# A change to a kernel

A Trainium2 kernel in raw Bass. Each change is traced through the code before it is run; then its result is given, and at the end why.

## The inputs

The reference program's inputs, by name, type and shape:

~~~text
x: float32 [64, 32, 256]
cond_2048: float32 [64, 256]
L0_cond_ada_w: float32 [256, 1536]
L0_cond_ada_b: float32 [1536]
L0_cond_qkv_w: float32 [256, 6144]
L0_cond_qkv_b: float32 [6144]
L0_cond_out_w: float32 [2048, 256]
L0_cond_out_b: float32 [256]
L0_cond_ffn_w1: float32 [256, 1024]
L0_cond_ffn_b1: float32 [1024]
L0_cond_ffn_w2: float32 [1024, 256]
L0_cond_ffn_b2: float32 [256]
L1_cond_W_ih: float32 [256, 768]
L1_cond_W_hh: float32 [256, 768]
L1_cond_b_ih: float32 [768]
L1_cond_b_hh: float32 [768]
L2_cond_rms_weight: float32 [256]
L2_cond_Wk: float32 [256, 256]
L2_cond_Wo: float32 [256, 256]
L2_cond_ln_gamma: float32 [256]
L2_cond_ln_beta: float32 [256]
L3_cond_coupling: float32 [256, 256]
L3_cond_bias: float32 [256]
~~~

## The kernel

This version passes the check below. Parts that the changes do not touch are left out, as marked.

~~~python
import numpy as np
import concourse.bass as bass
from concourse import mybir
F32 = mybir.dt.float32
F32R = mybir.dt.float32r
BF16 = mybir.dt.bfloat16
ACT = mybir.ActivationFunctionType
ALU = mybir.AluOpType
AX = mybir.AxisListType
P = 128
B, T, D = 64, 32, 256
KC = D // P
TOK = B * T
NG = 4
GT = TOK // NG
GB = B // NG
NT = GT // P
BT = P // T
HEADS, DH = 16, 128
NU = 4
HU = HEADS // NU
INNER = HEADS * DH
MLP = 4 * D
MC = MLP // P
NBLK, BLK = 8, T // 8
DT, EPSILON, ALPHA, BETA, CLAMP = 0.01, 0.08, 0.7, 0.8, 20.0
LN_EPS = 1e-6
A_P = EPSILON * DT / 2
WARM_GRU, WARM_RK = 28, 16
VEC = {}
_at = 0
for _name, _n in (("ada_b", 12), ("qkv_b", 48), ("out_b", 2), ("ffn_b1", 8), ("ffn_b2", 2), ("b_ih", 6),
                  ("b_hh", 6), ("rms_w", 2), ("ln_gamma", 2), ("ln_beta", 2), ("l3_bias", 2)):
    VEC[_name] = _at
    _at += _n
NVEC = _at
SHIFT1, SCALE1, GATE1, SHIFT2, SCALE2, GATE2 = range(6)
SOFT = ("max", "sub", "sum", "recip", "norm", "tr0", "tr1", "tr2", "tr3")
GATE = ("gate0", "add0", "gate1", "add1")
GRU_DVE = ("pre_r", "r_bias", "n_base", "pre_z", "r_hn", "pre_n", "z_h", "zc_n", "h")
GRU_ACT = ("r", "z", "zc", "n")
GRU_PE = ("r", "z", "hn")
RK_ACT = ("tanh", "square")
RK_DVE = ("Z1", "w1", "B1", "M1", "e2", "q2",
          "Z2", "w2", "B2", "M2", "e3", "q3",
          "Z3", "w3", "R", "B3", "M3", "e4", "q4",
          "Z4", "S3", "w4", "B4", "S4", "p_raw", "q_raw", "q", "p", "e1")
RK_POOL = ("Ea", "Eb", "h_row", "R1", "R1t", "d_row", "S1", "S1b", "g_row", "S2")
POOL_DVE = ("score_vec", "wo_sum", "wqr", "keys0", "keys1", "wo_mean", "wo_c", "rms_inv", "score", "score_max", "score_sub",
            "sum", "recip", "att_mul0", "att_sum0", "att0", "att_mul1", "att_sum1", "att1")
RK_START = 3
def at(step, events, name):
    return step * len(events) + events.index(name) + 1
def build(nc, xT, cond, ada_w, qkv_w, out_w, ffn_w1, ffn_w2, w_ih, w_hh, wk, wo, coup, vecs, out):
    from contextlib import ExitStack
    ctx = ExitStack()
    base = (nc.sbuf_base + 127) // 128 * 128
    end = nc.sbuf_usable_end
    KB = 1024
    def place(name, shape, dtype, offset):
        size = (int(np.prod(shape[1:])) * (2 if dtype == BF16 else 4) + 31) // 32 * 32
        assert offset + size <= end, (name, offset + size, end)
        return nc.alloc_sbuf_tensor_at(name, shape, dtype, offset=offset), offset + size
    def row(at_, *tiles):
        made = []
        for name, shape, dtype in tiles:
            t, at_ = place(name, shape, dtype, at_)
            made.append(t)
        return (*made, at_)
    with ctx:
        x_all, ada, vec, cnd, ones, eps_t, gb, idle, perm = row(
            base, ("x_all", [P, KC, TOK], F32), ("ada", [P, 12, B], F32), ("vec", [P, NVEC], F32),
            ("cnd", [P, KC, B], F32), ("ones", [P, P], F32),
            ("eps_t", [P, 8], F32), ("gb", [P, 8], F32), ("idle", [P, P], BF16))
# ... lines 75 to 91 left out
        (xtb, xtb_end) = row(a_w, ("xtb", [P, KC, T + 1, B], F32))
        (xorig, fc, fsq, frs, gel, ysc, ih_raw, hh, ih_hi, ih_lo, wk_sb, wo_sb, cp, blk, blk_part, f_end) = row(
            xtb_end, ("xorig", [P, KC, TOK], F32), ("fc", [P, KC, GT], F32),
            ("fsq", [P, KC, GT], F32), ("frs", [P, GT], F32), ("gel", [P, 2, GT], F32), ("ysc", [P, GT], F32),
            ("ih_raw", [P, KC, 3 * D], F32), ("hh", [P, KC, 3 * D], F32),
            ("ih_hi", [P, KC, 3 * D], F32R), ("ih_lo", [P, KC, 3 * D], F32R),
            ("wk_sb", [P, KC, D], F32), ("wo_sb", [P, KC, D], F32), ("cp", [P, KC, D], F32),
# ... lines 99 to 107 left out
            ("s_at", [P, NBLK, B], F32), ("s_mx", [P, 2, B], F32), ("s_wb", [P, NBLK, B], F32),
            ("att", [P, KC, B], F32), ("wo_c", [P, KC, D], F32), ("wo_m", [P, KC], F32))
        assert g_end <= a_w and l_end <= a_w
        RKN = ("q", "th", "qsq", "w", "Bk", "Z", "e_a", "e_b", "e_c", "e_d", "M", "Ea", "Eb", "R1", "R",
               "R1t", "S1", "S1b", "S2", "S3", "S4", "pr", "p", "third", "g_row", "h_row", "d_row", "qraw", "q2", "q3", "q4")
        rk = {}
        off = xtb_end
        for n in RKN:
            rk[n], off = place("rk_" + n, [P, KC, B], F32, off)
        assert off <= xtb_end + 16 * KB
        ps = ctx.enter_context(nc.psum_tensor("ps", [P, 8, 512], F32))
        PJ = (0, 1)
        SB = 2
        OB = (3, 4)
        YB = (5, 6)
        TB = 7
        MEAN_BANK, VAR_BANK = (*YB, *PJ), (OB[0], SB, *YB)
        def sem(name):
            return ctx.enter_context(nc.semaphore(name))
        ld_x, ld_x0, ld_v, ld_ada = sem("ld_x"), sem("ld_x0"), sem("ld_v"), sem("ld_ada")
# ... lines 128 to 140 left out
        up_done, gel_done, glo_done, down_done, fgate, ffn_out = (sem(n) for n in (
            "up_done", "gel_done", "glo_done", "down_done", "fgate", "ffn_out"))
        iw_hi, iw_lo, y0_hi, y_split, gi_mm, gi_act = (sem(n) for n in (
            "iw_hi", "iw_lo", "y0_hi", "y_split", "gi_mm", "gi_act"))
        h0, gru_pe, gru_act, gru_dve, gru_out = (sem(n) for n in ("h0", "gru_pe", "gru_act", "gru_dve", "gru_out"))
        p_pe, p_dve, p_act, p_keys, p_mean, p_cen, p_y, p_sq, p_var, p_dev, p_inv, p_norm, p_norm3, p_aff, p_add, blk_done, blk_turn = (
            sem(n) for n in ("p_pe", "p_dve", "p_act", "p_keys", "p_mean", "p_cen", "p_y", "p_sq", "p_var", "p_dev", "p_inv",
                             "p_norm", "p_norm3", "p_aff", "p_add", "blk_done", "blk_turn"))
        rk_pe, rk_act, rk_dve, rk_pool, rk_out, rk0, stored = (sem(n) for n in (
            "rk_pe", "rk_act", "rk_dve", "rk_pool", "rk_out", "rk0", "stored"))
        def col(name, i):
            return vec[:, VEC[name] + i:VEC[name] + i + 1]
        def ada_rows(which, g, c=None):
            lo = 2 * which
            bs = bass.ds(g * GB, GB) if not isinstance(g, int) else slice(g * GB, g * GB + GB)
            if c is not None:
                return ada[:, lo + c, bs].unsqueeze(2).to_broadcast([P, GB, T])
            return ada[:, lo:lo + 2, bs].unsqueeze(3).to_broadcast([P, KC, GB, T])
        def group(tile, g, c=None):
            ts = bass.ds(g * GT, GT) if not isinstance(g, int) else slice(g * GT, g * GT + GT)
            return tile[:, :, ts] if c is None else tile[:, c, ts]
        def by_batch(ap):
            return ap.rearrange("p (b t) -> p b t", t=T)
        def quarter(tile, j, c=None):
            rows = tile[:, :, 8 * j:8 * j + 8, :]
            return rows.rearrange("p c t b -> p c (t b)") if c is None else rows[:, c].rearrange("p t b -> p (t b)")
        def by_row(tile, j):
            return tile[:, 8 * j:8 * j + 8, :].rearrange("p t b -> p (t b)").unsqueeze(1).to_broadcast([P, KC, GT])
        counts_from_one = {"pe": (pv_done, out_done, down_done, gi_mm),
                           "act": (gel_done, gi_act),
                           "dve": (olo_done, gate_done, glo_done, fgate, gru_dve, rk_dve),
                           "pool": (ffn_out, gru_out, rk_out)}
        def start_counts(engine, name):
            for s in counts_from_one[name]:
                engine.sem_inc(s, RK_START if s is rk_dve else 1)
        block = ctx.enter_context(nc.Block())
        @block.sync
        def _(sp):
            sp.dma_start(vec[:, :], vecs).then_inc(ld_v, 16)
            sp.dma_start(cnd[:, :, :], cond).then_inc(ld_v, 16)
            sp.dma_start(x_all[:, :, 0:GT], xT[:, :, 0:GT]).then_inc(ld_x0, 16)
            sp.dma_start(ada_sb[:, :, :], ada_w).then_inc(ld_ada, 16)
            sp.dma_start(BD[:, 0:12, :].rearrange("p a b -> p (a b)"), qkv_w[0, :, 0, :]).then_inc(ld_w[0], 16)
            sp.dma_start(stage[:, :, :].rearrange("p a b -> p (a b)"), qkv_w[0, :, 1, :]).then_inc(ld_w[1], 16)
            sp.dma_start(x_all[:, :, GT:TOK], xT[:, :, GT:TOK]).then_inc(ld_x, 16)
            n = 0
            for u in range(1, NU + 1):
                for kc in range(KC if u < NU else 0):
                    if n == 0:
                        sp.wait_ge(w_rdy, 2)
                    else:
                        sp.wait_ge(pool_w, 2 * n)
                    sp.dma_start(stage[:, :, :].rearrange("p a b -> p (a b)"),
                                 qkv_w[u, :, kc, :]).then_inc(ld_stage, 16)
                    n += 1
                sp.wait_ge(pool_w, 2 * n)
                sp.dma_start(stage[:, 0:2, :].rearrange("p a b -> p (a b)"),
                             out_w[:, HU * (u - 1) * D:HU * u * D]).then_inc(ld_stage, 16)
                n += 1
            sp.wait_ge(proj_done, 12 * NU * NG)
            sp.dma_start(f1_raw[:, :, :], ffn_w1).then_inc(ld_ffn[0], 16)
            sp.dma_start(f2_raw[:, :, :], ffn_w2).then_inc(ld_ffn[1], 16)
            sp.wait_ge(gate_done, 1 + len(GATE) * NG)
            sp.wait_ge(out_done, 1 + HEADS * NG)
            sp.dma_start(xorig[:, :, :], xT).then_inc(ld_late, 16)
            sp.dma_start(ih_raw[:, :, :], w_ih).then_inc(ld_late, 16)
            sp.dma_start(hh[:, :, :], w_hh).then_inc(ld_late, 16)
            sp.dma_start(wk_sb[:, :, :], wk).then_inc(ld_late, 16)
            sp.dma_start(wo_sb[:, :, :], wo).then_inc(ld_late, 16)
            sp.dma_start(cp[:, :, :], coup).then_inc(ld_late, 16)
            for i in range(4):
                sp.wait_ge(rk_out, 1 + 8 * (i + 1))
                sp.dma_start(out[:, :, 8 * i:8 * i + 8, :], xtb[:, :, 8 * i:8 * i + 8, :]).then_inc(stored, 16)
            sp.wait_ge(stored, 64)
        @block.tensor
        def _(pe):
            start_counts(pe, "pe")
            def three(out_, pairs, first=True, last=True):
                n = 3 * len(pairs)
                i = 0
# ... lines 221 to 224 left out
                return r
            def stat(src, s):
                for c in range(KC):
                    r = pe.matmul(ps[:, TB, :], ones[:, :], src[c], start=c == 0, stop=c == KC - 1)
                r.then_inc(s, 1)
# ... lines 230 to 236 left out
            def ln_var(g):
                pe.wait_ge(ln_act, 2 * g + 1)
                stat([sq[:, c, :] for c in range(KC)], ln_pe)
# ... lines 240 to 303 left out
            FIRST = [("q", 0), ("k", 0), ("q", 1), ("k", 1), ("S", 0), ("q", 2), ("k", 2), ("S", 1), ("q", 3), ("k", 3),
                     ("S", 2), ("v", 0), ("S", 3), ("v", 1), ("v", 2), ("v", 3)]
            STEP = [("q", 0), ("k", 0), ("q", 1), ("k", 1), ("S", 0), ("q", 2), ("k", 2), ("S", 1), ("PV", 0), ("q", 3),
# ... lines 307 to 331 left out
            def l2_var(g):
                pe.wait_ge(l2_act, 2 * g + 1)
                stat([(fsq if not isinstance(g, int) or g else sq)[:, c, :] for c in range(KC)], l2_pe)
            def attention(g, last):
                for u in range(NU):
                    U = NU * g + u
# ... lines 338 to 375 left out
            def keep_warm(n):
                for _ in range(n):
                    pe.matmul(ps[:, TB, 0:P], idle[:, :], idle[:, :], start=True, stop=True)
# ... lines 379 to 408 left out
            def keys_mm(c):
                for k in range(KC):
                    r = pe.matmul(ps[:, PJ[c], :], wk_sb[:, k, c * P:c * P + P], blk[:, k, :, :].rearrange("p n b -> p (n b)"),
                                  start=k == 0, stop=k == KC - 1)
                r.then_inc(p_keys, 1)
            def mean_mm(j, bank):
                for c in range(KC):
                    r = pe.matmul(ps[:, bank, :], ones[:, :], xtb[:, c, 8 * j:8 * j + 8, :].rearrange("p t b -> p (t b)"),
                                  start=c == 0, stop=c == KC - 1)
                r.then_inc(p_mean, 1)
# ... lines 419 to 433 left out
            keep_warm(40)
            pe.wait_ge(p_dve, at(0, POOL_DVE, "att1"))
            for c in range(KC):
                for k in range(KC):
# ... lines 438 to 444 left out
                                  yt2[:, c, 8 * j:8 * j + 8, :].rearrange("p t b -> p (t b)"),
                                  start=c == 0, stop=c == KC - 1)
                r.then_inc(p_var, 1)
            pe.wait_ge(rk0, 2)
            with pe.Fori(0, T) as t:
                for k in range(4):
                    pe.wait_ge(rk_act, 8 * t + 2 * k + 1)
                    for c in range(KC):
                        for kk in range(KC):
                            r = pe.matmul(ps[:, SB if k % 2 == 0 else OB[0], c * B:c * B + B], cp[:, kk, c * P:c * P + P],
                                          rk["th"][:, kk, :], start=kk == 0, stop=kk == KC - 1)
                    r.then_inc(rk_pe, 1)
                    keep_warm(WARM_RK)
        @block.scalar
        def _(act):
            start_counts(act, "act")
            def ln_square(g):
                act.wait_ge(ln_dve, 2 * g + 1)
                if not isinstance(g, int) or g:
                    act.wait_ge(ln_pe, 2 * g)
                act.activation(sq[:, :, :], xc[:, :, :], ACT.Square).then_inc(ln_act, 1)
            def ln_sqrt(g):
                act.wait_ge(ln_pe, 2 * g + 2)
                if not isinstance(g, int) or g:
                    act.wait_ge(ln_pool, 3 * g)
                act.activation(rs[:, :], ps[:, TB, :], ACT.Sqrt, bias=eps_t[:, 0:1]).then_inc(ln_act, 1)
            def high(g):
                act.wait_ge(ln_pool, 3 * g + 3)
                if not isinstance(g, int) or g:
                    act.wait_ge(proj_done, 48 * g)
                act.activation(x_hi[:, :, :], xc[:, :, :], ACT.Copy).then_inc(x1_hi, 1)
            def query(n, u, h):
                act.wait_ge(proj_done, 12 * n + 2 * h + 1)
# ... lines 478 to 483 left out
            def value(n, i):
                act.wait_ge(proj_done, 12 * n + 8 + i + 1)
                if not (isinstance(n, int) and n == 0):
                    act.wait_ge(pv_done, 1 + 4 * n)
                act.activation(V[:, i, :], ps[:, PJ[0], :], ACT.Copy).then_inc(act_evac, 1)
            def exp(U):
                act.wait_ge(soft, len(SOFT) * U + 2)
                act.activation(Pr[:, :, :], Pr[:, :, :], ACT.Exp, scale=DH ** -0.5).then_inc(exp_done, 1)
            def out_high(U, u, h):
                act.wait_ge(pv_done, 1 + 4 * U + h + 1)
                act.wait_ge(out_done, 1 + 4 * U + max(h - 1, 0))
                act.activation(o_hi[:, h % 2, :], ps[:, OB[h % 2], :], ACT.Identity,
                               bias=col("qkv_b", 2 * HEADS + HU * u + h)).then_inc(ohi_done, 1)
# ... lines 497 to 526 left out
            def attention(g, last):
                for u in range(NU):
                    U = NU * g + u
# ... lines 530 to 598 left out
                def wait_dve(name):
                    act.wait_ge(gru_dve, 1 + at(t, GRU_DVE, name))
# ... lines 601 to 622 left out
            def squares(j):
                act.wait_ge(p_y, j + 1)
                act.activation(quarter(yt2, j), quarter(yt, j), ACT.Square).then_inc(p_sq, 1)
            def deviation(j):
                act.wait_ge(p_var, j + 1)
                act.activation(frs4[:, 8 * j:8 * j + 8, :].rearrange("p t b -> p (t b)"), ps[:, VAR_BANK[j], :], ACT.Sqrt,
                               bias=eps_t[:, 0:1]).then_inc(p_dev, 1)
            def affine(j):
                act.wait_ge(*((p_norm, j + 1) if j < 3 else (p_norm3, 1)))
                for c in range(KC):
                    r = act.activation(quarter(yt, j, c), quarter(yt, j, c), ACT.Identity, scale=col("ln_gamma", c),
                                       bias=col("ln_beta", c))
                r.then_inc(p_aff, 1)
# ... lines 636 to 643 left out
            for j in range(1, 4):
                affine(j)
            act.activation(gb[:, 7:8], gb[:, 0:1], ACT.Tanh)
            act.wait_ge(rk0, 2)
            with act.Fori(0, T) as t:
                for k in range(4):
                    qk_ = rk[("q", "q2", "q3", "q4")[k]]
                    if k:
                        act.wait_ge(rk_dve, RK_START + at(t, RK_DVE, ("q2", "q3", "q4")[k - 1]))
                    else:
                        act.wait_ge(rk_dve, RK_START + len(RK_DVE) * t - 2)
                    act.activation(rk["th"][:, :, :], qk_[:, :, :], ACT.Tanh).then_inc(rk_act, 1)
                    act.activation(rk["qsq"][:, :, :], qk_[:, :, :], ACT.Square).then_inc(rk_act, 1)
        @block.vector
        def _(dve):
            start_counts(dve, "dve")
# ... lines 660 to 662 left out
            def ln_center(g):
                dve.wait_ge(ln_pe, 2 * g + 1)
                if not isinstance(g, int) or g:
                    dve.wait_ge(x1_lo, g)
                dve.tensor_tensor(xc[:, :, :], group(x_all, g),
                                  ps[:, TB, :].unsqueeze(1).to_broadcast([P, KC, GT]), ALU.subtract).then_inc(ln_dve, 1)
            def ln_recip(g):
                dve.wait_ge(ln_act, 2 * g + 2)
                dve.reciprocal(rs[:, :], rs[:, :]).then_inc(ln_dve, 1)
            def low(g):
                dve.wait_ge(x1_hi, g + 1)
                dve.tensor_tensor(x_lo[:, :, :], xc[:, :, :], x_hi[:, :, :].bitcast(F32), ALU.subtract).then_inc(x1_lo, 1)
            def key(n, u, h):
                dve.wait_ge(proj_done, 12 * n + 2 * h + 2)
# ... lines 677 to 685 left out
            def out_low(U, u, h):
                dve.wait_ge(ohi_done, 4 * U + h + 1)
                dve.scalar_tensor_tensor(o_lo[:, h % 2, :], ps[:, OB[h % 2], :], col("qkv_b", 2 * HEADS + HU * u + h),
                                         o_hi[:, h % 2, :].bitcast(F32), ALU.add, ALU.subtract).then_inc(olo_done, 1)
            def soft_wait(U, name):
                dve.wait_ge(soft, at(U, SOFT, name))
            S = ps[:, SB, :].rearrange("p (a s) -> p a s", s=T)
# ... lines 693 to 717 left out
            def l2_recip(g):
                dve.wait_ge(l2_act, 2 * g + 2)
                f = rs if isinstance(g, int) and g == 0 else frs
                dve.reciprocal(f[:, :], f[:, :]).then_inc(l2_dve, 1)
            def m_low(g):
                dve.wait_ge(m_hi_s, g + 1)
                dve.tensor_tensor(m_lo[:, :, :], (xc if isinstance(g, int) and g == 0 else fc)[:, :, :], m_hi[:, :, :].bitcast(F32), ALU.subtract).then_inc(m_lo_s, 1)
# ... lines 725 to 757 left out
            def attention(g, last):
                for u in range(NU):
                    U = NU * g + u
# ... lines 761 to 835 left out
                def half(bank):
                    return ps[:, bank, 0:KC * B].rearrange("p (c b) -> p c b", b=B)
                def gates(part):
                    return gi[:, KC * part:KC * part + KC, bass.ds(t, 1), :].rearrange("p c t b -> p c (t b)")
                def mine(name):
                    dve.wait_ge(gru_dve, 1 + at(t, GRU_DVE, name))
# ... lines 842 to 867 left out
            def step(name, r):
                r.then_inc(p_dve, 1)
            def done(name):
                dve.wait_ge(p_dve, at(0, POOL_DVE, name))
            def center(j):
                dve.wait_ge(p_mean, j + 1)
                dve.tensor_tensor(quarter(yt, j), quarter(xtb, j),
                                  ps[:, MEAN_BANK[j], :].unsqueeze(1).to_broadcast([P, KC, GT]), ALU.subtract).then_inc(p_cen, 1)
# ... lines 876 to 922 left out
            def inverse(j):
                f4 = frs4[:, 8 * j:8 * j + 8, :]
                dve.wait_ge(p_dev, j + 1)
                dve.reciprocal(f4, f4).then_inc(p_inv, 1)
            for j in range(4):
                inverse(j)
            dve.wait_ge(p_inv, 4)
            dve.tensor_tensor(quarter(yt, 3), quarter(yt, 3), by_row(frs4, 3), ALU.mult).then_inc(p_norm3, 1)
            dve.tensor_copy(rk["q"][:, :, :], cnd[:, :, :])
            dve.wait_ge(rk_pool, 2)
            dve.tensor_tensor(rk["e_a"][:, :, :], rk["d_row"][:, :, :], cnd[:, :, :], ALU.subtract).then_inc(rk0, 1)
            dve.wait_ge(p_aff, 4)
            dve.tensor_tensor(quarter(xtb, 3), quarter(xtb, 3), quarter(yt, 3), ALU.add).then_inc(rk0, 1)
            dve.wait_ge(rk0, 2)
            r_ = {n: rk[n][:, :, :] for n in rk}
            STT = dve.scalar_tensor_tensor
            with dve.Fori(0, T) as t:
                def mine(name):
                    dve.wait_ge(rk_dve, RK_START + at(t, RK_DVE, name))
                def pool(name):
                    dve.wait_ge(rk_pool, 2 + at(t, RK_POOL, name))
                def sq_done(k):
                    dve.wait_ge(rk_act, 8 * t + 2 * k + 2)
                def a_of(k):
                    return ps[:, SB if k % 2 == 0 else OB[0], 0:KC * B].rearrange("p (c b) -> p c b", b=B)
                def inc(r):
                    r.then_inc(rk_dve, 1)
                M, Ad = ALU.mult, ALU.add
                names = ("q", "q2", "q3", "q4")
                es = ("e_a", "e_b", "e_c", "e_d")
                coef = (DT / 2, DT / 2, DT)
                for k in range(3):
                    ck, pk = coef[k], coef[k] * EPSILON
                    if k:
                        mine(f"e{k + 1}")
                    else:
                        dve.wait_ge(rk_dve, RK_START + len(RK_DVE) * t)
                    inc(STT(r_["Z"], r_[es[k]], ck, r_["q"], M, Ad))
                    sq_done(k)
                    inc(STT(r_["w"], r_["qsq"], -3.0, r_[names[k]], Ad, M))
                    if k == 2:
                        pool("R1t")
                        inc(STT(r_["R"], r_["q3"], 2 / 3, r_["R1t"], M, Ad))
                    mine(f"w{k + 1}")
                    inc(STT(r_["Bk"], r_["w"], -ck / 3, r_["Z"], M, Ad))
                    pool("Ea" if k < 2 else "Eb")
                    inc(STT(r_["M"], r_[es[k]], -pk * BETA, r_["Ea" if k < 2 else "Eb"], M, Ad))
                    mine(f"M{k + 1}")
                    inc(STT(r_[es[k + 1]], r_[names[k]], -pk, r_["M"], M, Ad))
                    dve.wait_ge(rk_pe, 4 * t + k + 1)
                    mine(f"B{k + 1}")
                    inc(STT(r_[names[k + 1]], a_of(k), ck, r_["Bk"], M, Ad))
                c4 = DT / 6
                mine("e4")
                inc(STT(r_["Z"], r_["e_d"], c4, r_["R"], M, Ad))
                pool("S2")
                inc(STT(r_["S3"], r_["e_d"], -(1 - A_P * BETA), r_["S2"], M, Ad))
                sq_done(3)
                inc(STT(r_["w"], r_["qsq"], -3.0 - 1 / c4, r_["q4"], Ad, M))
                mine("w4")
                inc(STT(r_["Bk"], r_["w"], -c4 / 3, r_["Z"], M, Ad))
                mine("S3")
                inc(STT(r_["S4"], r_["q4"], A_P, r_["S3"], M, Ad))
                mine("S4")
                inc(STT(r_["pr"], r_["S4"], 1 / 3, r_["h_row"], M, Ad))
                dve.wait_ge(rk_pe, 4 * t + 4)
                mine("B4")
                inc(STT(r_["qraw"], a_of(3), c4, r_["Bk"], M, Ad))
                mine("q_raw")
                inc(dve.tensor_scalar(r_["q"], r_["qraw"], CLAMP, -CLAMP, ALU.min, ALU.max))
                mine("p_raw")
                inc(dve.tensor_scalar(r_["p"], r_["pr"], CLAMP, -CLAMP, ALU.min, ALU.max))
                mine("p")
                inc(dve.tensor_tensor(r_["e_a"], r_["d_row"], r_["p"], ALU.subtract))
        @block.gpsimd
        def _(pool):
            start_counts(pool, "pool")
            TT, TS = pool.tensor_tensor, pool.tensor_scalar
            def modulate(buf, factors, which_scale, which_shift, g, s_dve, s_pool):
                pool.wait_ge(s_dve, 2 * g + 2)
                TT(buf[:, :, :], buf[:, :, :], factors[:, :].unsqueeze(1).to_broadcast([P, KC, GT]), ALU.mult).then_inc(s_pool, 1)
                pool.wait_ge(s_pool, 3 * g + 1)
                b4 = buf[:, :, :].rearrange("p c (b t) -> p c b t", t=T)
# ... lines 1006 to 1013 left out
            n = 0
            def split(hi, lo, src):
                nonlocal n
                pool.wait_ge(ld_stage, 16 * (n + 1))
# ... lines 1018 to 1054 left out
            def keep_state(j, s_):
                t = 8 * j + s_
                def row_(i):
                    return xtb[:, :, i, :] if isinstance(i, int) else xtb[:, :, bass.ds(i, 1), :].rearrange("p c t b -> p c (t b)")
# ... lines 1059 to 1068 left out
                elif i:
                    to = blk_part[:, :, :] if i < BLK - 1 else blk[:, :, n, :] if isinstance(n, int) else \
                        blk[:, :, bass.ds(n, 1), :].rearrange("p c n b -> p c (n b)")
                    TT(to, blk_part[:, :, :], row_(t), ALU.add).then_inc(blk_done, 1)
            pool.wait_ge(ffn_out, 1 + 4 * NG)
            pool.wait_ge(down_done, 1 + KC * NG)
            with pool.Fori(0, NG - 1) as j:
# ... lines 1076 to 1082 left out
            def normalise(j):
                pool.wait_ge(p_inv, j + 1)
                TT(quarter(yt, j), quarter(yt, j), by_row(frs4, j), ALU.mult).then_inc(p_norm, 1)
            def add_in(j):
                pool.wait_ge(p_aff, j + 1)
                TT(quarter(xtb, j), quarter(xtb, j), quarter(yt, j), ALU.add).then_inc(p_add, 1)
            normalise(0)
            normalise(1)
            add_in(0)
            normalise(2)
            pool.memset(rk["third"][:, :, :], 1 / 3)
            r_ = {n: rk[n][:, :, :] for n in rk}
            l3_bias = vec[:, VEC["l3_bias"]:VEC["l3_bias"] + KC].unsqueeze(2).to_broadcast([P, KC, B])
            pool.wait_ge(p_add, 1)
            TT(r_["d_row"], xtb[:, :, 0, :], l3_bias, ALU.add).then_inc(rk_pool, 1)
            pool.wait_ge(rk_pool, 1)
            TS(r_["g_row"], r_["d_row"], A_P * BETA, -A_P * ALPHA, ALU.mult, ALU.add).then_inc(rk_pool, 1)
            add_in(1)
            add_in(2)
            pool.wait_ge(rk0, 2)
            pool.wait_ge(p_add, 3)
            with pool.Fori(0, T) as t:
                def at_step(tile, i):
                    return tile[:, :, bass.ds(i, 1), :].rearrange("p c t b -> p c (t b)")
                def dve_(name):
                    pool.wait_ge(rk_dve, RK_START + at(t, RK_DVE, name))
                def mine(name):
                    pool.wait_ge(rk_pool, 2 + at(t, RK_POOL, name))
                pool.wait_ge(rk_dve, RK_START + len(RK_DVE) * t)
                pool.wait_ge(rk_pool, 2 + len(RK_POOL) * t)
                TT(r_["Ea"], r_["e_a"], r_["g_row"], ALU.add).then_inc(rk_pool, 1)
                mine("Ea")
                TT(r_["Eb"], r_["Ea"], r_["g_row"], ALU.add).then_inc(rk_pool, 1)
                TS(r_["h_row"], r_["d_row"], 1 - A_P * BETA / 3, A_P * ALPHA / 3, ALU.mult, ALU.add).then_inc(rk_pool, 1)
                dve_("q2")
                TT(r_["R1"], r_["q2"], r_["q"], ALU.subtract).then_inc(rk_pool, 1)
                mine("R1")
                TT(r_["R1t"], r_["R1"], r_["third"], ALU.mult).then_inc(rk_pool, 1)
                TT(r_["d_row"], at_step(xtb, t + 1), l3_bias, ALU.add).then_inc(rk_pool, 1)
                TT(r_["S1"], r_["e_a"], r_["e_b"], ALU.subtract).then_inc(rk_pool, 1)
                dve_("e3")
                mine("S1")
                TT(r_["S1b"], r_["S1"], r_["e_c"], ALU.subtract).then_inc(rk_pool, 1)
                TS(r_["g_row"], r_["d_row"], A_P * BETA, -A_P * ALPHA, ALU.mult, ALU.add).then_inc(rk_pool, 1)
                mine("S1b")
                TT(r_["S2"], r_["S1b"], r_["e_c"], ALU.subtract).then_inc(rk_pool, 1)
                xt = xtb[:, :, bass.ds(t, 1), :].rearrange("p c t b -> p c (t b)")
                dve_("q")
                TT(xt, xt, r_["q"], ALU.add).then_inc(rk_out, 1)
def _features(a):
    a = np.asarray(a)
    return np.moveaxis(a.reshape(-1, P, *a.shape[1:]), 0, 1)
def kernel(**inputs):
# ... lines 1136 to 1158 left out
    args = [nc.dram_tensor(k, v.shape, mybir.dt.from_np(v.dtype), kind="ExternalInput").ap() for k, v in arrays.items()]
    out = nc.dram_tensor("out", (P, KC, T, B), F32, kind="ExternalOutput").ap()
# ... lines 1161 to 1165 left out
~~~

## The check

Each version is built for the chip and then run in the instruction-level simulator with its race detector on. The run must end, and the outputs must be finite and agree with the reference within bounds. A version can fail by a data race, a semaphore race, a deadlock, NaN or inf, wrong values, a read of memory that it has not written, or a refusal by the build. The simulator fills memory that was never written with NaN and refuses most reads of bytes that still belong to an earlier tile.

## Change 1, to the kernel above

~~~diff
--- before.py
+++ after.py
@@ -25,8 +25,20 @@
 NBLK, BLK = 8, T // 8
 DT, EPSILON, ALPHA, BETA, CLAMP = 0.01, 0.08, 0.7, 0.8, 20.0
 LN_EPS = 1e-6
-A_P = EPSILON * DT / 2
-WARM_GRU, WARM_RK = 28, 16
+WARM_GRU, WARM_RK = 28, 4
+C_ = DT / 2
+A_ = EPSILON * C_
+SHIFT = ALPHA / BETA
+K2 = 1 - A_ * BETA
+K3 = 1 - A_ * BETA * K2
+K4 = 1 - 2 * A_ * BETA * K3
+K5 = 1 - (A_ * BETA / 3) * (1 + 2 * K2 + 2 * K3 + K4)
+W1 = (A_ * C_ / 3) * (1 - BETA * (2 * A_ - 2 * A_ ** 2 * BETA + 2 * A_ ** 3 * BETA ** 2))
+W2 = (A_ * C_ / 3) * (2 - BETA * (2 * A_ - 2 * A_ ** 2 * BETA))
+W3 = (A_ * C_ / 3) * (2 - 2 * A_ * BETA)
+W4 = A_ * C_ / 3
+Q_IN_Z3, Q_IN_Z4, Q2_IN_Z4 = 1 + 2 * A_ ** 2 * BETA * C_, 1 + 2 * A_ ** 3 * BETA ** 2 * C_, 1 + 2 * A_ ** 2 * BETA * C_
+assert np.float32(Q_IN_Z3) == np.float32(Q_IN_Z4) == np.float32(Q2_IN_Z4) == np.float32(1)
 VEC = {}
 _at = 0
 for _name, _n in (("ada_b", 12), ("qkv_b", 48), ("out_b", 2), ("ffn_b1", 8), ("ffn_b2", 2), ("b_ih", 6),
@@ -40,15 +52,16 @@
 GRU_DVE = ("pre_r", "r_bias", "n_base", "pre_z", "r_hn", "pre_n", "z_h", "zc_n", "h")
 GRU_ACT = ("r", "z", "zc", "n")
 GRU_PE = ("r", "z", "hn")
-RK_ACT = ("tanh", "square")
-RK_DVE = ("Z1", "w1", "B1", "M1", "e2", "q2",
-          "Z2", "w2", "B2", "M2", "e3", "q3",
-          "Z3", "w3", "R", "B3", "M3", "e4", "q4",
-          "Z4", "S3", "w4", "B4", "S4", "p_raw", "q_raw", "q", "p", "e1")
-RK_POOL = ("Ea", "Eb", "h_row", "R1", "R1t", "d_row", "S1", "S1b", "g_row", "S2")
+RK_ACT = ("th1a", "th1b", "sq1", "V4", "V5", "th2a", "th2b", "sq2", "Da", "Db", "th3a", "th3b", "sq3", "th4a", "th4b", "sq4", "V3")
+RK_DVE = ("q", "Z2", "w1", "y1", "q2a", "q2b",
+          "t3", "Z3", "w2", "q3a", "s1", "q3b",
+          "Z4", "s2", "w3", "y3", "q4a", "q4b",
+          "s3", "s4", "P", "w4", "qa", "U2", "qb")
+RK_POOL = ("store", "U4", "m", "b4", "E1", "U3")
 POOL_DVE = ("score_vec", "wo_sum", "wqr", "keys0", "keys1", "wo_mean", "wo_c", "rms_inv", "score", "score_max", "score_sub",
             "sum", "recip", "att_mul0", "att_sum0", "att0", "att_mul1", "att_sum1", "att1")
 RK_START = 3
+RK_ACT_START, RK_POOL_START = 5, 2
 def at(step, events, name):
     return step * len(events) + events.index(name) + 1
 def build(nc, xT, cond, ada_w, qkv_w, out_w, ffn_w1, ffn_w2, w_ih, w_hh, wk, wo, coup, vecs, out):
@@ -108,19 +121,21 @@
             ("s_at", [P, NBLK, B], F32), ("s_mx", [P, 2, B], F32), ("s_wb", [P, NBLK, B], F32),
             ("att", [P, KC, B], F32), ("wo_c", [P, KC, D], F32), ("wo_m", [P, KC], F32))
         assert g_end <= a_w and l_end <= a_w
-        RKN = ("q", "th", "qsq", "w", "Bk", "Z", "e_a", "e_b", "e_c", "e_d", "M", "Ea", "Eb", "R1", "R",
-               "R1t", "S1", "S1b", "S2", "S3", "S4", "pr", "p", "third", "g_row", "h_row", "d_row", "qraw", "q2", "q3", "q4")
+        RKN = ("q", "qraw", "q2", "q3", "q4", "qsq", "w", "w4", "y1", "y3", "Z2", "Z3", "Z4", "t3", "E1", "U2", "U3", "U4",
+               "V3", "V4", "V5", "m", "b4", "s1", "s2", "s3", "s4", "P", "D0", "D1", "D2", "th0", "th1")
         rk = {}
         off = xtb_end
         for n in RKN:
             rk[n], off = place("rk_" + n, [P, KC, B], F32, off)
-        assert off <= xtb_end + 16 * KB
+        cpc, ident, db, off = row(off, ("cpc", [P, KC, D], F32), ("ident", [P, P], F32), ("db", [P, 8], F32))
+        assert off <= xtb_end + 24 * KB
         ps = ctx.enter_context(nc.psum_tensor("ps", [P, 8, 512], F32))
         PJ = (0, 1)
         SB = 2
         OB = (3, 4)
         YB = (5, 6)
         TB = 7
+        RK_BANK = ((SB, OB[0]), (OB[1], YB[0]))
         MEAN_BANK, VAR_BANK = (*YB, *PJ), (OB[0], SB, *YB)
         def sem(name):
             return ctx.enter_context(nc.semaphore(name))
@@ -146,8 +161,8 @@
         p_pe, p_dve, p_act, p_keys, p_mean, p_cen, p_y, p_sq, p_var, p_dev, p_inv, p_norm, p_norm3, p_aff, p_add, blk_done, blk_turn = (
             sem(n) for n in ("p_pe", "p_dve", "p_act", "p_keys", "p_mean", "p_cen", "p_y", "p_sq", "p_var", "p_dev", "p_inv",
                              "p_norm", "p_norm3", "p_aff", "p_add", "blk_done", "blk_turn"))
-        rk_pe, rk_act, rk_dve, rk_pool, rk_out, rk0, stored = (sem(n) for n in (
-            "rk_pe", "rk_act", "rk_dve", "rk_pool", "rk_out", "rk0", "stored"))
+        rk_pe, rk_act, rk_dve, rk_pool, rk0, db_done, id_ones, id_done, stored = (sem(n) for n in (
+            "rk_pe", "rk_act", "rk_dve", "rk_pool", "rk0", "db_done", "id_ones", "id_done", "stored"))
         def col(name, i):
             return vec[:, VEC[name] + i:VEC[name] + i + 1]
         def ada_rows(which, g, c=None):
@@ -169,10 +184,10 @@
         counts_from_one = {"pe": (pv_done, out_done, down_done, gi_mm),
                            "act": (gel_done, gi_act),
                            "dve": (olo_done, gate_done, glo_done, fgate, gru_dve, rk_dve),
-                           "pool": (ffn_out, gru_out, rk_out)}
+                           "pool": (ffn_out, gru_out)}
         def start_counts(engine, name):
             for s in counts_from_one[name]:
-                engine.sem_inc(s, RK_START if s is rk_dve else 1)
+                engine.sem_inc(s, RK_START - 1 if s is rk_dve else 1)
         block = ctx.enter_context(nc.Block())
         @block.sync
         def _(sp):
@@ -209,7 +224,7 @@
             sp.dma_start(wo_sb[:, :, :], wo).then_inc(ld_late, 16)
             sp.dma_start(cp[:, :, :], coup).then_inc(ld_late, 16)
             for i in range(4):
-                sp.wait_ge(rk_out, 1 + 8 * (i + 1))
+                sp.wait_ge(rk_pool, RK_POOL_START + (at(8 * (i + 1), RK_POOL, "store") if i < 3 else len(RK_POOL) * T - 1))
                 sp.dma_start(out[:, :, 8 * i:8 * i + 8, :], xtb[:, :, 8 * i:8 * i + 8, :]).then_inc(stored, 16)
             sp.wait_ge(stored, 64)
         @block.tensor
@@ -445,16 +460,47 @@
                                   yt2[:, c, 8 * j:8 * j + 8, :].rearrange("p t b -> p (t b)"),
                                   start=c == 0, stop=c == KC - 1)
                 r.then_inc(p_var, 1)
+            def coupled(k, c, kk, first, last):
+                return pe.matmul(ps[:, RK_BANK[k % 2][c], 0:B], cpc[:, kk, c * P:c * P + P], rk[f"th{k % 2}"][:, kk, :],
+                                 start=first, stop=last)
+            def linear(k, z):
+                for c in range(KC):
+                    pe.matmul(ps[:, RK_BANK[k % 2][c], 0:B], ident[:, :], rk[z][:, c, :], start=True, stop=False)
+            def tanh_done(t, k, half):
+                pe.wait_ge(rk_act, RK_ACT_START + at(t, RK_ACT, f"th{k}{half}"))
+            pe.wait_ge(id_done, 1)
             pe.wait_ge(rk0, 2)
-            with pe.Fori(0, T) as t:
-                for k in range(4):
-                    pe.wait_ge(rk_act, 8 * t + 2 * k + 1)
-                    for c in range(KC):
-                        for kk in range(KC):
-                            r = pe.matmul(ps[:, SB if k % 2 == 0 else OB[0], c * B:c * B + B], cp[:, kk, c * P:c * P + P],
-                                          rk["th"][:, kk, :], start=kk == 0, stop=kk == KC - 1)
-                    r.then_inc(rk_pe, 1)
-                    keep_warm(WARM_RK)
+            for t in range(T):
+                tanh_done(t, 1, "a")
+                coupled(1, 0, 0, True, False)
+                coupled(1, 1, 0, True, False)
+                tanh_done(t, 1, "b")
+                coupled(1, 0, 1, False, True).then_inc(rk_pe, 1)
+                coupled(1, 1, 1, False, True).then_inc(rk_pe, 1)
+                pe.wait_ge(rk_dve, RK_START + at(t, RK_DVE, "Z2"))
+                linear(2, "Z2")
+                tanh_done(t, 2, "a")
+                coupled(2, 0, 0, False, False)
+                tanh_done(t, 2, "b")
+                coupled(2, 0, 1, False, True).then_inc(rk_pe, 1)
+                coupled(2, 1, 0, False, False)
+                coupled(2, 1, 1, False, True).then_inc(rk_pe, 1)
+                keep_warm(WARM_RK)
+                tanh_done(t, 3, "a")
+                coupled(3, 0, 0, True, False)
+                coupled(3, 1, 0, True, False)
+                tanh_done(t, 3, "b")
+                coupled(3, 0, 1, False, True).then_inc(rk_pe, 1)
+                coupled(3, 1, 1, False, True).then_inc(rk_pe, 1)
+                pe.wait_ge(rk_dve, RK_START + at(t, RK_DVE, "Z4"))
+                linear(4, "Z4")
+                tanh_done(t, 4, "a")
+                coupled(4, 0, 0, False, False)
+                tanh_done(t, 4, "b")
+                coupled(4, 0, 1, False, True).then_inc(rk_pe, 1)
+                coupled(4, 1, 0, False, False)
+                coupled(4, 1, 1, False, True).then_inc(rk_pe, 1)
+                keep_warm(WARM_RK)
         @block.scalar
         def _(act):
             start_counts(act, "act")
@@ -644,16 +690,46 @@
             for j in range(1, 4):
                 affine(j)
             act.activation(gb[:, 7:8], gb[:, 0:1], ACT.Tanh)
+            def drive(t):
+                for c in range(KC):
+                    act.activation(rk[f"D{t % 3}"][:, c, :], xtb[:, c, t, :], ACT.Identity, scale=C_,
+                                   bias=db[:, c:c + 1]).then_inc(rk_act, 1)
+            def scaled(name, factor):
+                act.activation(rk[name][:, :, :], rk["P"][:, :, :], ACT.Copy, scale=factor).then_inc(rk_act, 1)
+            act.wait_ge(db_done, 1)
+            act.wait_ge(p_add, 1)
+            drive(0)
+            drive(1)
+            act.wait_ge(rk_dve, RK_START)
+            scaled("V3", K3)
             act.wait_ge(rk0, 2)
-            with act.Fori(0, T) as t:
-                for k in range(4):
-                    qk_ = rk[("q", "q2", "q3", "q4")[k]]
-                    if k:
-                        act.wait_ge(rk_dve, RK_START + at(t, RK_DVE, ("q2", "q3", "q4")[k - 1]))
-                    else:
-                        act.wait_ge(rk_dve, RK_START + len(RK_DVE) * t - 2)
-                    act.activation(rk["th"][:, :, :], qk_[:, :, :], ACT.Tanh).then_inc(rk_act, 1)
-                    act.activation(rk["qsq"][:, :, :], qk_[:, :, :], ACT.Square).then_inc(rk_act, 1)
+            for t in range(T):
+                def dve_done(name, step=t):
+                    act.wait_ge(rk_dve, RK_START + at(step, RK_DVE, name))
+                def tanhs(k, src, step, names):
+                    for c in range(KC):
+                        if step >= 0:
+                            dve_done(names[c], step)
+                        act.activation(rk[f"th{k % 2}"][:, c, :], rk[src][:, c, :], ACT.Tanh).then_inc(rk_act, 1)
+                def square(src, factor):
+                    act.activation(rk["qsq"][:, :, :], rk[src][:, :, :], ACT.Square, scale=factor ** 0.5).then_inc(rk_act, 1)
+                tanhs(1, "qraw", t - 1, ("qa", "qb"))
+                dve_done("q")
+                square("q", C_ / 3)
+                scaled("V4", K4)
+                scaled("V5", K5)
+                tanhs(2, "q2", t, ("q2a", "q2b"))
+                square("q2", C_ / 3)
+                if t + 2 < T:
+                    drive(t + 2)
+                else:
+                    act.sem_inc(rk_act, KC)
+                tanhs(3, "q3", t, ("q3a", "q3b"))
+                square("q3", 2 * C_ / 3)
+                tanhs(4, "q4", t, ("q4a", "q4b"))
+                square("q4", C_ / 9)
+                dve_done("P")
+                scaled("V3", K3)
         @block.vector
         def _(dve):
             start_counts(dve, "dve")
@@ -928,72 +1004,93 @@
                 inverse(j)
             dve.wait_ge(p_inv, 4)
             dve.tensor_tensor(quarter(yt, 3), quarter(yt, 3), by_row(frs4, 3), ALU.mult).then_inc(p_norm3, 1)
-            dve.tensor_copy(rk["q"][:, :, :], cnd[:, :, :])
-            dve.wait_ge(rk_pool, 2)
-            dve.tensor_tensor(rk["e_a"][:, :, :], rk["d_row"][:, :, :], cnd[:, :, :], ALU.subtract).then_inc(rk0, 1)
+            dve.tensor_scalar(db[:, 0:KC], vec[:, VEC["l3_bias"]:VEC["l3_bias"] + KC], C_, -C_ * SHIFT, ALU.mult,
+                              ALU.add).then_inc(db_done, 1)
+            dve.tensor_scalar(cpc[:, :, :], cp[:, :, :], C_, None, ALU.mult)
+            dve.tensor_copy(rk["qraw"][:, :, :], cnd[:, :, :])
+            dve.tensor_scalar(rk["P"][:, :, :], cnd[:, :, :], C_, -C_ * SHIFT, ALU.mult, ALU.add).then_inc(rk_dve, 1)
             dve.wait_ge(p_aff, 4)
             dve.tensor_tensor(quarter(xtb, 3), quarter(xtb, 3), quarter(yt, 3), ALU.add).then_inc(rk0, 1)
-            dve.wait_ge(rk0, 2)
             r_ = {n: rk[n][:, :, :] for n in rk}
             STT = dve.scalar_tensor_tensor
-            with dve.Fori(0, T) as t:
-                def mine(name):
-                    dve.wait_ge(rk_dve, RK_START + at(t, RK_DVE, name))
-                def pool(name):
-                    dve.wait_ge(rk_pool, 2 + at(t, RK_POOL, name))
-                def sq_done(k):
-                    dve.wait_ge(rk_act, 8 * t + 2 * k + 2)
-                def a_of(k):
-                    return ps[:, SB if k % 2 == 0 else OB[0], 0:KC * B].rearrange("p (c b) -> p c b", b=B)
+            M, Ad, Su = ALU.mult, ALU.add, ALU.subtract
+            dve.wait_ge(rk_dve, RK_START)
+            dve.wait_ge(rk_act, 4)
+            STT(r_["U2"], r_["P"], -K2, r_["D0"], M, Ad).then_inc(rk0, 1)
+            dve.wait_ge(rk0, 2)
+            for t in range(T):
+                def mine(name, step=t):
+                    dve.wait_ge(rk_dve, RK_START + at(step, RK_DVE, name))
+                def pool(name, step=t):
+                    dve.wait_ge(rk_pool, RK_POOL_START + at(step, RK_POOL, name))
+                def act_done(name):
+                    dve.wait_ge(rk_act, RK_ACT_START + at(t, RK_ACT, name))
+                def coupling(k, c):
+                    dve.wait_ge(rk_pe, 8 * t + 2 * (k - 1) + c + 1)
+                    return ps[:, RK_BANK[k % 2][c], 0:B]
+                def half(name, c):
+                    return rk[name][:, c, :]
                 def inc(r):
                     r.then_inc(rk_dve, 1)
-                M, Ad = ALU.mult, ALU.add
-                names = ("q", "q2", "q3", "q4")
-                es = ("e_a", "e_b", "e_c", "e_d")
-                coef = (DT / 2, DT / 2, DT)
-                for k in range(3):
-                    ck, pk = coef[k], coef[k] * EPSILON
-                    if k:
-                        mine(f"e{k + 1}")
-                    else:
-                        dve.wait_ge(rk_dve, RK_START + len(RK_DVE) * t)
-                    inc(STT(r_["Z"], r_[es[k]], ck, r_["q"], M, Ad))
-                    sq_done(k)
-                    inc(STT(r_["w"], r_["qsq"], -3.0, r_[names[k]], Ad, M))
-                    if k == 2:
-                        pool("R1t")
-                        inc(STT(r_["R"], r_["q3"], 2 / 3, r_["R1t"], M, Ad))
-                    mine(f"w{k + 1}")
-                    inc(STT(r_["Bk"], r_["w"], -ck / 3, r_["Z"], M, Ad))
-                    pool("Ea" if k < 2 else "Eb")
-                    inc(STT(r_["M"], r_[es[k]], -pk * BETA, r_["Ea" if k < 2 else "Eb"], M, Ad))
-                    mine(f"M{k + 1}")
-                    inc(STT(r_[es[k + 1]], r_[names[k]], -pk, r_["M"], M, Ad))
-                    dve.wait_ge(rk_pe, 4 * t + k + 1)
-                    mine(f"B{k + 1}")
-                    inc(STT(r_[names[k + 1]], a_of(k), ck, r_["Bk"], M, Ad))
-                c4 = DT / 6
-                mine("e4")
-                inc(STT(r_["Z"], r_["e_d"], c4, r_["R"], M, Ad))
-                pool("S2")
-                inc(STT(r_["S3"], r_["e_d"], -(1 - A_P * BETA), r_["S2"], M, Ad))
-                sq_done(3)
-                inc(STT(r_["w"], r_["qsq"], -3.0 - 1 / c4, r_["q4"], Ad, M))
+                if t:
+                    mine("qb", t - 1)
+                    inc(dve.tensor_scalar(r_["q"], r_["qraw"], CLAMP, -CLAMP, ALU.min, ALU.max))
+                else:
+                    inc(dve.tensor_copy(r_["q"], r_["qraw"]))
+                mine("q")
+                inc(STT(r_["Z2"], r_["q"], 1 - A_ * C_, r_["U2"], M, Ad))
+                act_done("sq1")
+                inc(STT(r_["w"], r_["qsq"], -(C_ + 1), r_["q"], Ad, M))
+                pool("E1", t - 1)
+                mine("w1")
+                inc(dve.tensor_tensor(r_["y1"], r_["E1"], r_["w"], Su))
+                for c in range(KC):
+                    a1 = coupling(1, c)
+                    if c == 0:
+                        mine("y1")
+                    inc(dve.tensor_tensor(half("q2", c), a1, half("y1", c), Ad))
+                pool("U3", t - 1)
+                inc(STT(r_["t3"], r_["U3"], 2.0, r_["q"], M, Ad))
+                mine("t3")
+                inc(STT(r_["Z3"], r_["q2"], -2 * A_ * C_, r_["t3"], M, Ad))
+                act_done("sq2")
+                inc(STT(r_["w"], r_["qsq"], -C_, r_["q2"], Ad, M))
+                a2 = coupling(2, 0)
+                mine("w2")
+                inc(dve.tensor_tensor(half("q3", 0), a2, half("w", 0), Su))
+                act_done("V5")
+                inc(STT(r_["s1"], r_["q"], W1, r_["V5"], M, Ad))
+                inc(dve.tensor_tensor(half("q3", 1), coupling(2, 1), half("w", 1), Su))
+                pool("b4")
+                mine("q3b")
+                inc(STT(r_["Z4"], r_["q3"], 2 * (1 - A_ * C_), r_["b4"], M, Ad))
+                inc(STT(r_["s2"], r_["q2"], W2, r_["s1"], M, Ad))
+                act_done("sq3")
+                inc(STT(r_["w"], r_["qsq"], -2 * C_, r_["q3"], Ad, M))
+                mine("w3")
+                inc(dve.tensor_tensor(r_["y3"], r_["Z3"], r_["w"], Su))
+                for c in range(KC):
+                    a3 = coupling(3, c)
+                    if c == 0:
+                        mine("y3")
+                    inc(STT(half("q4", c), a3, 2.0, half("y3", c), M, Ad))
+                inc(STT(r_["s3"], r_["q3"], W3, r_["s2"], M, Ad))
+                mine("s3")
+                inc(STT(r_["s4"], r_["q4"], W4, r_["s3"], M, Ad))
+                mine("s4")
+                inc(dve.tensor_scalar(r_["P"], r_["s4"], C_ * (CLAMP - SHIFT), C_ * (-CLAMP - SHIFT), ALU.min, ALU.max))
+                act_done("sq4")
+                inc(STT(r_["w4"], r_["qsq"], -(C_ + 1) / 3, r_["q4"], Ad, M))
+                a4 = coupling(4, 0)
                 mine("w4")
-                inc(STT(r_["Bk"], r_["w"], -c4 / 3, r_["Z"], M, Ad))
-                mine("S3")
-                inc(STT(r_["S4"], r_["q4"], A_P, r_["S3"], M, Ad))
-                mine("S4")
-                inc(STT(r_["pr"], r_["S4"], 1 / 3, r_["h_row"], M, Ad))
-                dve.wait_ge(rk_pe, 4 * t + 4)
-                mine("B4")
-                inc(STT(r_["qraw"], a_of(3), c4, r_["Bk"], M, Ad))
-                mine("q_raw")
-                inc(dve.tensor_scalar(r_["q"], r_["qraw"], CLAMP, -CLAMP, ALU.min, ALU.max))
-                mine("p_raw")
-                inc(dve.tensor_scalar(r_["p"], r_["pr"], CLAMP, -CLAMP, ALU.min, ALU.max))
-                mine("p")
-                inc(dve.tensor_tensor(r_["e_a"], r_["d_row"], r_["p"], ALU.subtract))
+                inc(STT(half("qraw", 0), a4, 1 / 3, half("w4", 0), M, Su))
+                if t + 1 < T:
+                    inc(STT(r_["U2"], r_["P"], -K2, r_[f"D{(t + 1) % 3}"], M, Ad))
+                else:
+                    dve.sem_inc(rk_dve, 1)
+                inc(STT(half("qraw", 1), coupling(4, 1), 1 / 3, half("w4", 1), M, Su))
+            dve.wait_ge(rk_dve, RK_START + len(RK_DVE) * T)
+            dve.tensor_scalar(r_["q"], r_["qraw"], CLAMP, -CLAMP, ALU.min, ALU.max).then_inc(rk_dve, 1)
         @block.gpsimd
         def _(pool):
             start_counts(pool, "pool")
@@ -1090,45 +1187,44 @@
             normalise(1)
             add_in(0)
             normalise(2)
-            pool.memset(rk["third"][:, :, :], 1 / 3)
-            r_ = {n: rk[n][:, :, :] for n in rk}
-            l3_bias = vec[:, VEC["l3_bias"]:VEC["l3_bias"] + KC].unsqueeze(2).to_broadcast([P, KC, B])
-            pool.wait_ge(p_add, 1)
-            TT(r_["d_row"], xtb[:, :, 0, :], l3_bias, ALU.add).then_inc(rk_pool, 1)
-            pool.wait_ge(rk_pool, 1)
-            TS(r_["g_row"], r_["d_row"], A_P * BETA, -A_P * ALPHA, ALU.mult, ALU.add).then_inc(rk_pool, 1)
             add_in(1)
             add_in(2)
+            r_ = {n: rk[n][:, :, :] for n in rk}
+            pool.memset(r_["m"], 1.0).then_inc(id_ones, 1)
+            pool.wait_ge(id_ones, 1)
+            pool.affine_select(ident[:, :], rk["m"][:, :, :].rearrange("p c b -> p (c b)"), [[-1, P]], ALU.is_equal, 0.0, base=0,
+                               channel_multiplier=1).then_inc(id_done, 1)
+            pool.wait_ge(p_add, 3)
+            pool.wait_ge(rk_dve, RK_START)
+            pool.wait_ge(rk_act, RK_ACT_START)
+            TT(r_["E1"], r_["D0"], r_["P"], ALU.subtract).then_inc(rk_pool, 1)
+            TT(r_["U3"], r_["D0"], r_["V3"], ALU.subtract).then_inc(rk_pool, 1)
             pool.wait_ge(rk0, 2)
-            pool.wait_ge(p_add, 3)
-            with pool.Fori(0, T) as t:
-                def at_step(tile, i):
-                    return tile[:, :, bass.ds(i, 1), :].rearrange("p c t b -> p c (t b)")
+            def keep(t):
+                pool.wait_ge(rk_dve, RK_START + at(t + 1, RK_DVE, "q"))
+                TT(xtb[:, :, t, :], xtb[:, :, t, :], r_["q"], ALU.add).then_inc(rk_pool, 1)
+            for t in range(T):
+                drow, dnext = r_[f"D{t % 3}"], r_[f"D{(t + 1) % 3}"]
                 def dve_(name):
                     pool.wait_ge(rk_dve, RK_START + at(t, RK_DVE, name))
-                def mine(name):
-                    pool.wait_ge(rk_pool, 2 + at(t, RK_POOL, name))
-                pool.wait_ge(rk_dve, RK_START + len(RK_DVE) * t)
-                pool.wait_ge(rk_pool, 2 + len(RK_POOL) * t)
-                TT(r_["Ea"], r_["e_a"], r_["g_row"], ALU.add).then_inc(rk_pool, 1)
-                mine("Ea")
-                TT(r_["Eb"], r_["Ea"], r_["g_row"], ALU.add).then_inc(rk_pool, 1)
-                TS(r_["h_row"], r_["d_row"], 1 - A_P * BETA / 3, A_P * ALPHA / 3, ALU.mult, ALU.add).then_inc(rk_pool, 1)
-                dve_("q2")
-                TT(r_["R1"], r_["q2"], r_["q"], ALU.subtract).then_inc(rk_pool, 1)
-                mine("R1")
-                TT(r_["R1t"], r_["R1"], r_["third"], ALU.mult).then_inc(rk_pool, 1)
-                TT(r_["d_row"], at_step(xtb, t + 1), l3_bias, ALU.add).then_inc(rk_pool, 1)
-                TT(r_["S1"], r_["e_a"], r_["e_b"], ALU.subtract).then_inc(rk_pool, 1)
-                dve_("e3")
-                mine("S1")
-                TT(r_["S1b"], r_["S1"], r_["e_c"], ALU.subtract).then_inc(rk_pool, 1)
-                TS(r_["g_row"], r_["d_row"], A_P * BETA, -A_P * ALPHA, ALU.mult, ALU.add).then_inc(rk_pool, 1)
-                mine("S1b")
-                TT(r_["S2"], r_["S1b"], r_["e_c"], ALU.subtract).then_inc(rk_pool, 1)
-                xt = xtb[:, :, bass.ds(t, 1), :].rearrange("p c t b -> p c (t b)")
-                dve_("q")
-                TT(xt, xt, r_["q"], ALU.add).then_inc(rk_out, 1)
+                def act_(name):
+                    pool.wait_ge(rk_act, RK_ACT_START + at(t, RK_ACT, name))
+                if t:
+                    keep(t - 1)
+                else:
+                    pool.sem_inc(rk_pool, 1)
+                act_("V4")
+                TT(r_["U4"], drow, r_["V4"], ALU.subtract).then_inc(rk_pool, 1)
+                dve_("q2b")
+                TT(r_["m"], r_["q2"], r_["q"], ALU.subtract).then_inc(rk_pool, 1)
+                pool.wait_ge(rk_pool, RK_POOL_START + at(t, RK_POOL, "m"))
+                TT(r_["b4"], r_["U4"], r_["m"], ALU.add).then_inc(rk_pool, 1)
+                if t + 1 < T:
+                    dve_("P")
+                    TT(r_["E1"], dnext, r_["P"], ALU.subtract).then_inc(rk_pool, 1)
+                    act_("V3")
+                    TT(r_["U3"], dnext, r_["V3"], ALU.subtract).then_inc(rk_pool, 1)
+            keep(T - 1)
 def _features(a):
     a = np.asarray(a)
     return np.moveaxis(a.reshape(-1, P, *a.shape[1:]), 0, 1)
~~~

### Trace

1. The hunks, in order.
- Constants: `WARM_RK` 16 to 4. `A_P` goes. `C_`, `A_`, `SHIFT`, `K2`..`K5`, `W1`..`W4` and an assert arrive.
- Event lists: `RK_ACT` has 17 names, `RK_DVE` 25, `RK_POOL` 6. Starts are 5, 3 and 2.
- Space: 33 `rk` tiles plus `cpc`, `ident`, `db`; the bound goes from 16 KB to 24 KB. `RK_BANK` = ((2,3),(4,5)).
- Semaphores: `rk_out` goes; `db_done`, `id_ones`, `id_done` come. `rk_dve` starts at 2.
- SP waits on `rk_pool` instead of `rk_out`.
- PE, ACT, DVE and Pool: the dynamic loop becomes 32 unrolled steps, with new waits and filler `sem_inc`s.

2. Constants. A_ = 0.08·0.005 = 4e-4. The largest excess in the assert is 2·1.6e-7·0.8·0.005 ≈ 1.3e-9, below half a float32 step at 1, so the assert holds.

3. Space. 33 tiles of 2·64·4 = 512 B are 16,896. Adding `cpc` 2,048, `ident` 512 and `db` 32 gives 19,488, against 24,576. The old 16 KB is exactly `xorig`; the new part lies in the first 3,104 B of `fc` (4,096 B). The printed uses of `fc` belong to the FFN, and the new writers run after the GRU and the pooling. Lines 99 to 107 are left out, so other aliases of those bytes cannot be checked.

4. DVE counts. The code issues q, Z2, w1, y1, q2a, q2b, t3, Z3, w2, q3a, s1, q3b, Z4, s2, w3, y3, q4a, q4b, s3, s4, P, w4, qa, U2, qb, the list's order. Start is 2, plus the initial `P` = 3. At t = 31 `dve.sem_inc(rk_dve, 1)` stands for U2. The end wait is 3+800 = 803 and the last clamp gives 804; `keep(31)` waits 3+25·32+1 = 804.

5. ACT counts. `drive(0)`, `drive(1)` and V3 give 5. A step gives 2+1+1+1+2+1+2+2+1+2+1+1 = 17, in list order; at t = 30, 31 `act.sem_inc(rk_act, KC)` fills Da and Db.

6. Pool counts. E1 = 1, U3 = 2. DVE at t = 0 waits 2−6+5 = 1 for E1 and 2 for U3. Total is 2+31·6+4+1 = 193; SP's last wait is 2+192−1 = 193. For i = 0 it waits 2+49 = 51, the store in step 8, which is `keep(7)`. All agree.

7. Start-up for a cycle. ACT runs `affine(1..3)`, then waits `db_done` and `p_add` 1. DVE signals `db_done` and `P` before waiting on `p_aff` 4. Pool reaches `add_in(2)` using `p_aff` 3, then needs `rk_act` 5, which needs only `P` and the drives. DVE's U2 needs `rk_act` 4 and lifts `rk0` to 2. No wait leads back to itself.

8. Does `drive(8)` at t = 6 read `xtb` before `add_in(1)`? ACT waits only for `p_add` 1, but Pool's first E1 stands behind `pool.wait_ge(p_add, 3)`. DVE y1 at t = 0 waits for E1, and ACT's `tanhs(2, ...)` waits for q2a after it. Quarter 3 is covered by `rk0` 2.

9. PSUM. k = 1 writes banks 4, 5; k = 2 writes 2, 3; k = 3 reuses 4, 5 after th3a, which waits q3a, after q2b has read them. k = 4 rewrites 2, 3 after Z4, past q3b. Next step k = 1 waits th1a, hence qa, after q4b; k = 2 waits Z2, behind qb. Counts are 8 a step; DVE waits 8t+2(k−1)+c+1, so 1..8 at t = 0 and 249..256 at t = 31. Each bank opens with one `start=True` and then accumulates, as the Trainium skill requires of an accumulation group. Banks 2, 3, 5 had ACT's variance reads; `rk0` 2 follows `p_dev` 4 on DVE.

10. DVE read-after-write on itself, which the skill says needs a semaphore. Z2 follows `mine("q")`; w1 the same; y1 `mine("w1")`; q2 `mine("y1")`; Z3 `mine("t3")` at 7 covers q2b; Z4 `mine("q3b")` at 12 covers s1 for s2; y3 `mine("w3")` covers s2 for s3; s4 `mine("s3")` covers q4b; U2 reads `P` after `mine("w4")`. None is open.

11. Reuse across engines, middle trip t = 15. `D2` (17%3) is overwritten by `drive(17)`; its last reader is U4 of t = 14, covered by DVE's b4 wait then. `V3` is rewritten after P(15), past t3, which waited for U3 of t = 14. `V4` by the b4 chain; `V5` is read by s1 before the next q. `P` is overwritten after V5 (`act_done`), E1 and U3. `qsq` is rewritten only after the DVE event that follows its reader. `th0` and `th1` are rewritten after PE results were consumed. `q` is rewritten after b4, which follows `keep` and m. `E1` and `U3` are rewritten after P and V3.

12. First reads. `ident` comes from `m` via `id_ones`, and PE waits `id_done`. The select keeps p − i = 0, a 128-wide identity. `cpc` and `qraw` precede U2 on DVE, so `rk0` 2 covers them. `db` columns 0:2 are written before `db_done`. Operands: Pool touches only SBUF, and each DVE instruction has at most one PSUM tensor.

13. Values. y1 = q + C(d−p+q−q³/3), then + C·a1. P2 = K2·P + A·C·q gives Z2. P3 gives Z3 minus a term below float32. The final q is (q2+2q3+q4−q)/3 plus a third of stage 4, matching Z4, b4, w4 and factor 1/3. W1..W4 and K5 follow from p's sum. Clamp bounds are shifted and scaled by C. `tanh` reads unclamped `qraw`, but beyond ±20 tanh is saturated. The initial state is `cnd` for both, as before.

14. The fillers. Can `act.sem_inc(rk_act, KC)` at t = 30 land before `sq2` completes? No wait separates them. The skill warns that an increment on a sequencer-only instruction may fire while an earlier engine instruction is in flight. If so, rk_act with th2a counted is base+6 and becomes base+8, meeting PE's th2b wait (7) and DVE's sq2 wait (8) early. Pool's filler after U3 is alike in kind, with only the `rk0` wait between; DVE's at t = 31 has no waiter at the affected count. Whether `sem_inc` is such an instruction, or takes its place behind earlier completions on the engine, is shown neither by the code nor by the skill. This stays open.

15. Weighing. Counts, hazards, banks, space and algebra all close on printed lines. The riskiest new access is PE's read of `th0` half b at t = 30, ordered by `tanh_done(t, 2, "b")` provided the filler keeps its place after the activations. If it does not, a semaphore race would come first. With no certain fault, a pass is the forecast, with that reserve.

Verdict before the run: it passes the check (chance of passing: 64 in 100).

### Result

The version failed with a semaphore race.

~~~text
SemaphoreRace: DVE (I-7553) waits for semaphore $179 rk_pool >= 1, which can be met by Pool (I-9735) (incremented it to 1) and also by Pool (I-9738) (incremented it to 3): on hardware the wait may pass after either.
~~~

## Trying a fix

Step 14 found it: I-9738 is Pool's filler `pool.sem_inc(rk_pool, 1)` at t = 0, reaching 3 unordered behind E1 (I-9735, to 1), while I-7553 is DVE's `pool("E1", t - 1)`, count 1. ACT's filler shares the slip; both need a wait on prior completions.

~~~diff
--- before.py
+++ after.py
@@ -724,4 +724,5 @@
                     drive(t + 2)
                 else:
+                    act.wait_ge(rk_act, RK_ACT_START + at(t, RK_ACT, "sq2"))
                     act.sem_inc(rk_act, KC)
                 tanhs(3, "q3", t, ("q3a", "q3b"))
@@ -1213,4 +1214,5 @@
                     keep(t - 1)
                 else:
+                    pool.wait_ge(rk_pool, RK_POOL_START)
                     pool.sem_inc(rk_pool, 1)
                 act_("V4")
~~~

Pool's filler now follows counts 1 and 2, and ACT's follows `sq2`, so neither can stand in for an earlier completion. Each engine waits only for work it has already issued, and no count or byte moves. DVE's filler needs nothing: it follows `mine("w4")`, and the later waits, 803 and 804, count it. A hidden fault in aliased bytes from left-out lines or in the values remains possible, but a pass is likely. Chance of passing: 85 in 100.

The patched version passed the check.

The run confirms that with both waits no semaphore race or hidden second fault shows; it was not run on a chip. The patch cures the fault. Pool gives up queuing U4 at t = 0 behind an unfinished E1 or U3. ACT gives up nothing in order, since th3a was already meant to follow `sq2` through w2 and q3a. The ACT hunk was not tested alone, so the run does not prove its need.

## Why change 1 failed

The Trainium skill's PSUM page decides: semaphore operations run on the sequencer, which waits only for earlier instructions to be dispatched, so such an increment is no completion signal. `pool.wait_ge(rk0, 2)` gives no order here: DVE makes both `rk0` increments before its wait for E1, and neither follows E1 or U3. Before the change every `rk_pool` increment was attached to a compute instruction. By that rule a chip would be exposed too; not run.

The trace in hindsight. Step 14 went wrong. It reached the hazard, then left it open: "Whether `sem_inc` is such an instruction ... is shown neither by the code nor by the skill". The PSUM page lists semaphore operations among sequencer-only instructions, so the question was closed against the version. The step also passed over Pool's filler as "alike in kind" without putting in the counts that step 6 had already written down. Those counts showed the race before the run.

Step 15 then forecast a pass on a reserve that should have decided the case. Its claim that the hazards "all close on printed lines" was false, and it put the greatest risk on PE's read of `th0` where the message names DVE's wait. The same claim about space went too far, since step 3 had left the aliases in lines 99 to 107 unchecked. Step 8 leans on that same wait, but its conclusion stands, because the filler too comes after `pool.wait_ge(p_add, 3)`.

Steps 4 to 6 recount correctly, but step 6's "All agree" settles only totals, not which increment meets a wait. The ACT race of step 14 (th2b at base+7, sq2 at base+8) is sound under the same rule, though the message does not name it; the patched version orders that filler after `sq2`. Step 14's remark on DVE's filler at t = 31 holds.

To carry over. When a bare `sem_inc` pads a semaphore that engine instructions also increment, list the waits that do not count it, and show for each that the `sem_inc` is ordered after that wait or after the increments that the wait counts. Matching totals do not settle this.
